# A change to a kernel

A Trainium2 kernel in raw Bass. Each change is traced through the code before it is run; then its result is given, and at the end why.

## The inputs

The reference program's inputs, by name, type and shape:

~~~text
L0_attn_x_bld: float32 [2, 1024, 128]
L0_attn_Wq: float32 [128, 16, 64]
L0_attn_Wkv_down: float32 [128, 32]
L0_attn_Wk_up: float32 [32, 16, 64]
L0_attn_Wv_up: float32 [32, 16, 64]
L0_attn_Wout: float32 [16, 64, 128]
L0_ffn_base_W: float32 [128, 128]
L0_ffn_base_b: float32 [128]
L0_ffn_shared_A: float32 [16, 128]
L0_ffn_shared_B: float32 [128, 16]
L0_ffn_routed_A: float32 [6, 16, 128]
L0_ffn_routed_B: float32 [6, 128, 16]
L0_ffn_router_W: float32 [6, 128]
L0_ffn_router_b: float32 [6]
L0_c: float32 [2, 128]
L0_wmod: float32 [128, 768]
L1_attn_in_proj_w: float32 [384, 128]
L1_attn_in_proj_b: float32 [384]
L1_attn_out_w: float32 [128, 128]
L1_attn_out_b: float32 [128]
L1_ffn_norm_w: float32 [128]
L1_ffn_w_macro: float32 [4, 128]
L1_ffn_w_micro: float32 [4, 2, 128]
L1_ffn_w1: float32 [8, 256, 128]
L1_ffn_w2: float32 [8, 128, 256]
L1_c: float32 [2, 128]
L1_wmod: float32 [128, 768]
~~~

## The kernel

This version passes the check below. Parts that the changes do not touch are left out, as marked.

~~~python
from contextlib import ExitStack
import numpy as np
import concourse.bass as bass
from concourse import mybir
F32 = mybir.dt.float32
F16 = mybir.dt.float16
BF16 = mybir.dt.bfloat16
ALU = mybir.AluOpType
ACT = mybir.ActivationFunctionType
AX = mybir.AxisListType
P = 128
B, L, D = 2, 1024, 128
T = B * L
NT = T // P
CH = 512
NC = T // CH
H0, C0, HD0 = 16, 32, 64
GR = 4
NG = B * H0 // GR
QB = L // P
# ... lines 21 to 23 left out
NEG = -1e30
LN_EPS = 1e-5
TILES = [
# ... lines 27 to 32 left out
]
NTL = len(TILES)
# ... lines 35 to 57 stand in the diff
UNITS = 2 * NC * E1
HALF = 2 * E1
# ... lines 60 to 64 left out
LATER_Q = [(n // 2, n % 2) for n in range(2, 2 * NG)]
def fills_of(k):
    return list(range(sum(SHARE[:k]), sum(SHARE[:k + 1])))
def later_q_of(k):
    return LATER_Q[2 * k:2 * k + 2]
def program(nc, a, out):
    with ExitStack() as ctx:
        def sb(name, shape, dt=F32):
            return ctx.enter_context(nc.sbuf_tensor(name, shape, dt))
        def sem(name):
            return ctx.enter_context(nc.semaphore(name))
        bank = [ctx.enter_context(nc.psum_tensor(f"bank{i}", [P, CH], F32)) for i in range(2)]
        stT = ctx.enter_context(nc.psum_tensor("stT", [P, 2, 2 * CH], F32))
# ... lines 78 to 84 stand in the diff
        xT = sb("xT", [P, T])
        xc = sb("xc", [P, T])
        sq = sb("sq", [P, T])
        rstd = sb("rstd", [P, T])
        hT = sb("hT", [P, T])
# ... lines 90 to 92 left out
        mod = sb("mod", [P, 2, 6, B])
# ... lines 94 to 102 left out
        earlier = sb("earlier", [P, E0, E0])
# ... lines 104 to 115 left out
        spread = sb("spread", [104, E1, P], F16)
        attn = ExitStack()
        def sa(name, shape, dt=F32):
            return attn.enter_context(nc.sbuf_tensor(name, shape, dt))
        wqT = sa("wqT", [HD0, H0, D])
# ... lines 121 to 131 stand in the diff
        q_lo0 = sa("q_lo0", [P, NG // 2, L], F16)
        q_hi = [q_hi0[:], xc[:].bitcast(F16).rearrange("p (g t) -> p g t", t=L)]
# ... lines 134 to 144 stand in the diff
        attn.close()
        lg = sb("lg", [P, NT, 12])
# ... lines 147 to 153 left out
        wxT = sb("wxT", [NR, T])
# ... lines 155 to 167 left out
        w1h = sb("w1h", [P, 2, E1 * F1], F16)
        w2h = sb("w2h", [P, 2, E1 * F1], F16)
        xnh = sb("xnh", [P, 2, T], F16)
        cT16 = sb("cT16", [104, T], F16)
        hid = sb("hid", [P, HB, 2 * CH])
        hidh = sb("hidh", [P, HH, 2, 2 * CH], F16)
        S = {n: sem(n) for n in (
# ... lines 175 to 186 stand in the diff
            "small_loaded", "w12_loaded", "consts_b", "logits", "exp_in", "exp_out", "weights_ready",
            "wx_turned", "wxT_ready", "low_product", "low_ready", "ffn_product", "ffn_ready", "x_ffn",
            "prep", "bias_product", "k_product", "k_biased", "hwin_ready", "q_product", "v_product", "q_ready", "k_ready",
            "v_ready", "s_product", "max_ready",
            "sub_ready", "exp_ready", "p_turned", "pT_ready", "o_product", "inv_ready",
            "o_ready", "att_product", "att_ready", "x_att",
            "w_hi", "w_lo", "dchain", "pchain")}
        E = {n: sem("e_" + n) for n in (
            "xn", "xn_hi", "xn_lo", "logits", "exp_in", "exp_out", "weights_ready", "cw_turned", "c_hi", "c_lo", "pre", "act",
            "hid_w", "hid_hi", "hid_lo_even", "hid_lo_odd", "y", "cb", "z")}
        x_final = sem("x_final")
# ... lines 198 to 207 stand in the diff
            return NC * k + (2 if name == "h" and k == 3 else 0) + v
        def next_half(u):
            g = u // HALF + 1
            return (g // 2, g % 2, u % HALF) if 0 <= u and g < 4 else (0, 0, -1)
        def need(eng, s, v):
            if not isinstance(v, int) or v > 0:
                eng.wait_ge(s, v)
        def windows(eng, body):
            def slot(j):
                body(j, lambda d: (j - d, (j - d) % 2) if 0 <= j - d < NT else None)
# ... lines 218 to 224 left out
        def shifted_pieces(c):
            b, at = c // 2, (c % 2) * CH
# ... lines 227 to 239 left out
        def _(sp):
            for c in range(NC):
                sp.dma_start(x_rows[:, 4 * c:4 * c + 4, :], x_dram[:, 4 * c:4 * c + 4, :]).then_inc(x_loaded[c], 16)
                if c == 0:
                    sp.dma_start(cT[:, 0, :], a["c0T"]).then_inc(S["c_loaded"], 16)
                    sp.dma_start(cT[:, 1, :], a["c1T"]).then_inc(S["c_loaded"], 16)
                if c == 1:
                    sp.dma_start(wmod[:, 0, :], a["wmod0"]).then_inc(S["c_loaded"], 16)
                    sp.dma_start(wmod[:, 1, :], a["wmod1"]).then_inc(S["c_loaded"], 16)
            sp.dma_start(wqT[:], a["wqT"]).then_inc(S["w_attn_loaded"], 16)
# ... lines 250 to 278 stand in the diff
            for c in range(NC):
                sp.wait_ge(S["out_rows"], c + 1)
                sp.dma_start(out_dram[:, 4 * c:4 * c + 4, :], x_rows[:, 4 * c:4 * c + 4, :]).then_inc(S["stored"], 16)
            sp.wait_ge(S["stored"], 16 * NC)
        @block.gpsimd
        def _(pool):
            pool.memset(identf[:], 0.0).then_inc(S["ident_step"], 1)
            pool.wait_ge(S["ident_step"], 1)
            pool.affine_select(out=identf[:], in_=identf[:], compare_op=ALU.not_equal, fill=1.0, base=0,
                               pattern=[[-1, P]], channel_multiplier=1).then_inc(S["ident_step"], 1)
# ... lines 289 to 302 stand in the diff
            pool.memset(wv_eo[:], 0.0).then_inc(W["pchain"], 1)
            pool.memset(ones_eo[:], 1.0).then_inc(W["pchain"], 1)
            pool.wait_ge(W["pchain"], 5)
            pool.affine_select(out=earlier[:], in_=earlier[:], compare_op=ALU.is_ge, fill=0.0, base=-1,
                               pattern=[[1, E0], [-1, E0]], channel_multiplier=0).then_inc(W["pchain"], 1)
            pool.affine_select(out=head_of[:], in_=head_of[:], compare_op=ALU.is_ge, fill=0.0, base=0,
                               pattern=[[-HD1, NH]], channel_multiplier=1).then_inc(W["pchain"], 1)
            pool.affine_select(out=spread[:], in_=spread[:], compare_op=ALU.not_equal, fill=1.0, base=0,
                               pattern=[[-1, E1], [0, P]], channel_multiplier=1).then_inc(W["pchain"], 1)
            pool.affine_select(out=ones_eo[:], in_=ones_eo[:], compare_op=ALU.is_ge, fill=0.0, base=0,
                               pattern=[[-WIN, 2], [0, HD1]], channel_multiplier=1).then_inc(W["pchain"], 1)
            pool.wait_ge(W["pchain"], 9)
            pool.affine_select(out=head_of[:], in_=head_of[:], compare_op=ALU.is_ge, fill=0.0, base=HD1 - 1,
                               pattern=[[HD1, NH]], channel_multiplier=-1).then_inc(W["pchain"], 1)
            pool.affine_select(out=spread[:], in_=spread[:], compare_op=ALU.not_equal, fill=1.0, base=-96,
                               pattern=[[-1, E1], [0, P]], channel_multiplier=1).then_inc(W["pchain"], 1)
            pool.affine_select(out=ones_eo[:], in_=ones_eo[:], compare_op=ALU.is_ge, fill=0.0, base=WIN - 1,
                               pattern=[[WIN, 2], [0, HD1]], channel_multiplier=-1).then_inc(W["pchain"], 1)
            pool.wait_ge(W["small_loaded"], 16 * 12)
# ... lines 322 to 359 stand in the diff
            pool.wait_ge(N["h"], norm_count(2, "h", h2_count))
            pool.wait_ge(W["k_biased"], NC)
            def window(j, stage):
                if stage(2):
                    i, q = stage(2)
                    need(pool, W["v_product"], i - 1)
                    pool.sem_inc(S["pool_passed"], 1)
                    pool.tensor_copy(hwin[:, q, :], hT[:, bass.ds(i * P, P)]).then_inc(W["hwin_ready"], 1)
                if stage(0):
                    i, q = stage(0)
                    need(pool, W["s_product"], i - 1)
                    pool.sem_inc(S["pool_passed"], 1)
# ... lines 372 to 383 left out
        def _(pe):
            mm = pe.matmul
# ... lines 386 to 398 left out
            def norm(k, x_ready, centre):
# ... lines 400 to 405 left out
                def var(c):
# ... lines 407 to 409 left out
                    mm(quad[2 + c % 2], mean_w[:], sq[:, c * CH:(c + 1) * CH], start=True, stop=True)\
                        .then_inc(N["var"], 1)
                for i in range(NC + 1):
                    if i < NC and centre:
                        mean(i)
# ... lines 415 to 421 stand in the diff
            pe.wait_ge(S["qk_ready"], 1)
            def latents(c):
                pe.wait_ge(N["h"], norm_count(0, "h", c + 1))
# ... lines 425 to 431 stand in the diff
                b = g // GR
                if n < 2:
                    pe.wait_ge(N["h"], norm_count(0, "h", c + 1))
                if n == 2:
                    pe.wait_ge(S["lat_ready"], NC)
                    pe.wait_ge(S["lat_top"], NC)
                if n >= 4:
                    pe.wait_ge(S["q_staged"], n - 3)
                mm(q_bank(n), qk[:, (g % GR) * P:(g % GR + 1) * P],
                   hT[:, b * L + c * CH:b * L + (c + 1) * CH], start=True, stop=True).then_inc(S["q_product"], 1)
            pe.wait_ge(N["ln"], norm_count(0, "ln", NC))
            queries(0, 0)
            queries(0, 1)
            for c in range(NC):
                latents(c)
            for i in range(NT):
                m = mm(bankY[:, i * C0:(i + 1) * C0], hT[:, i * P:(i + 1) * P], wkv[:, 0, :], start=True, stop=True)
            m.then_inc(S["latO_product"], 1)
            for g in range(H0 // GR):
                for j in range(GR):
                    h = GR * g + j
# ... lines 453 to 561 stand in the diff
            for i in range(NT):
                if i % 4 == 0:
                    pe.wait_ge(N["h"], norm_count(1, "h", i // 4 + 1))
                m = mm(bank[0][:, i * E0:(i + 1) * E0], hT[:, i * P:(i + 1) * P], rw[:], start=True, stop=True)
            m.then_inc(W["logits"], 1)
            lowb, outb = (bank[1], bankY), (bankM, bank[0])
            def low(c):
                if c >= 2:
                    pe.wait_ge(W["low_ready"], c - 1)
                mm(lowb[c % 2][0:NR, :], downT[:], hT[:, c * CH:(c + 1) * CH], start=True, stop=True)\
# ... lines 572 to 672 left out
            def logits(k, h):
                pe.wait_ge(E["xn"], NC * k + 2 * h + 2)
                need(pe, E["c_lo"], NC * k + 2 * h)
                for i in range(NT // 2):
                    at = (NT // 2 * h + i) * P
# ... lines 678 to 693 left out
            def first_product(u):
# ... lines 695 to 699 left out
                for f in range(2):
                    at = e * F1 + f * P
# ... lines 702 to 712 left out
            def second_product(u):
# ... lines 714 to 719 left out
                for n, (f, wp, hp) in enumerate([(f, *p) for f in range(2) for p in ((0, 0), (0, 1), (1, 0))]):
                    at = (2 * e + f) * P
# ... lines 722 to 764 left out
        def _(act):
            A = nc.scalar.activation
# ... lines 767 to 769 left out
            for c in range(NC):
                act.wait_ge(S["x_turned"], c + 1)
                A(xT[:, c * CH:(c + 1) * CH], quad[c], ACT.Copy).then_inc(S["xT_ready"], 1)
            def norm(k, eps, centre):
                for i in range(NC + 1):
                    if i < NC:
                        cs = slice(i * CH, (i + 1) * CH)
                        act.wait_ge(N["centred"], norm_count(k, "centred", i + 1))
                        A(sq[:, cs], xc[:, cs], ACT.Square).then_inc(N["squared"], 1)
                    if i >= 1:
                        cs = slice((i - 1) * CH, i * CH)
                        act.wait_ge(N["var"], norm_count(k, "var", i))
                        A(rstd[:, cs], quad[2 + (i - 1) % 2], ACT.Ln, bias=epsc[:, eps:eps + 1]).then_inc(N["ln"], 1)
                        act.wait_ge(N["ln"], norm_count(k, "ln", i))
                        A(rstd[:, cs], rstd[:, cs], ACT.Exp, scale=-0.5).then_inc(N["rstd"], 1)
            norm(0, 0, True)
            act.wait_ge(S["qk_product"], 1)
            A(qk[:], bank[0][:], ACT.Copy, scale=HD0 ** -0.5).then_inc(S["qk_ready"], 1)
# ... lines 788 to 794 stand in the diff
                act.wait_ge(S["q_product"], n + 1)
                A(q_hi[g // GR][:, g % GR, c * CH:(c + 1) * CH], q_bank(n), ACT.Copy).then_inc(S["q_hi_ready"], 1)
                if n >= 2:
                    need(act, S["q_lo_later"], n - 3)
                    A(q_stage[n % 2], q_bank(n), ACT.Copy).then_inc(S["q_staged"], 1)
            queries(0, 0)
# ... lines 801 to 854 stand in the diff
            act.wait_ge(W["w12_loaded"], 32)
            for dst, src in ((w1h, w1), (w2h, w2)):
                A(dst[:, 0, :], src[:], ACT.Copy, scale=UP).then_inc(W["w_hi"], 1)
            for c in range(NC):
                act.wait_ge(W["wx_turned"], c + 1)
                A(wxT[:, c * CH:(c + 1) * CH], quad[c][0:NR, :], ACT.Copy).then_inc(W["wxT_ready"], 1)
            outb = (bankM, bank[0])
            for c in range(NC):
# ... lines 863 to 865 left out
                A(ffn[:, c % 2, :], outb[c % 2][:], ACT.Identity, bias=bb[:]).then_inc(W["ffn_ready"], 1)
# ... lines 867 to 994 left out
        def _(dve):
# ... lines 996 to 1038 left out
            def latents(c):
                cs = slice(c * CH, (c + 1) * CH)
                dve.wait_ge(S["lat_hi"], c + 1)
                V.tensor_tensor(lat[64:96, cs], bank[c % 2][64:96, :], lat_hi[64:96, cs], ALU.subtract)\
                    .then_inc(S["lat_ready"], 1)
            def queries(g, c):
                n = 2 * g + c
                dve.wait_ge(S["q_hi_ready"], n + 1)
                cs = slice(c * CH, (c + 1) * CH)
                V.tensor_tensor(q_lo[g // GR][:, g % GR, cs], q_bank(n), q_hi[g // GR][:, g % GR, cs],
                                ALU.subtract).then_inc(S["q_lo_ready"], 1)
            queries(0, 0)
            queries(0, 1)
            for c in range(NC):
                latents(c)
            dve.wait_ge(S["vo_product"], 1)
# ... lines 1055 to 1106 stand in the diff
                ins.then_inc(W["dchain"], 1)
                dve.wait_ge(W["dchain"], chain2[0])
            def softmax_in(x, k):
                g, n = x.shape[2], x.shape[3]
                m = st[:, k, :, 0:g]
                then(V.tensor_reduce(m, x, AX.X, ALU.max))
                then(V.tensor_tensor(x, x, m.unsqueeze(3).broadcast_to([P, NT, g, n]), ALU.subtract))
# ... lines 1114 to 1230 left out
            HT = NT // 2
            lgh, prh = lg[:, 0:HT], pr[:, 0:HT]
            macro, micro = prh[:, :, 0:NGR], prh[:, :, NGR:12].rearrange("p t (g e) -> p t g e", e=2)
            stm, stu, best, den, first = st[:, 0, 0:HT, 0:1], st[:, 1, 0:HT], st[:, 2, 0:HT], st[:, 3, 0:HT], \
# ... lines 1235 to 1324 left out
            for u in range(UNITS):
                k, h, s = next_half(u - 1)
                at = u - 1
# ... lines 1328 to 1378 left out
~~~

## The check

Each version is built for the chip and then run in the instruction-level simulator with its race detector on. The run must end, and the outputs must be finite and agree with the reference within bounds. A version can fail by a data race, a semaphore race, a deadlock, NaN or inf, wrong values, a read of memory that it has not written, or a refusal by the build. The simulator fills memory that was never written with NaN and refuses most reads of bytes that still belong to an earlier tile.

## Change 1, to the kernel above

~~~diff
--- before.py
+++ after.py
@@ -35,23 +35,19 @@
 MASKED = {0: 0, 1: 1, 4: 2, 5: 3}
 SUB = 2 * NTL
 CHUNK_END = {1: 0, 5: 1}
-ROW_BLOCKS = [(7, 0, 2), (7, 3), (6, 1, 2), (6, 0, 3), (1, 4, 4), (5, 5)]
-assert sorted(i for step in ROW_BLOCKS for i in step) == [i for i in range(QB) for x in range(2)]
-def row_units():
-    units, share = [], []
-    for pair in range(GR // 2):
-        heads = [2 * pair] * QB
-        for step in ROW_BLOCKS:
-            for i in step:
-                units.append((heads[i], i))
-                heads[i] += 1
-            share.append(len(step))
-    return units, share
-UNITS_A, SHARE = row_units()
-NU = len(UNITS_A)
-NUH = NU * 2 // GR
-HEAD_FIRST = {j: min(n for n, u in enumerate(UNITS_A) if u[0] == j) for j in range(GR)}
-TURN_AT = (NTL, 1)
+BURSTS = [(6, 1), (5, 1), (6, 0), (7, 0), (7, 1), (4, 1), (1, 0), (2, 0), (3, 0), (4, 0), (5, 0), (0, 0)]
+NB = len(BURSTS)
+assert sorted(BURSTS) == [(i, h) for i in range(QB) for h in range(1 + (i >= 4))]
+PRE, EXTRA = NB + 2, (1, 3, 9, 11)
+STEPS = SUB * NG
+PROJECT = 6
+def bursts_of(t):
+    first = PRE + t + sum(x < t for x in EXTRA)
+    return [m for m in range(first, first + 1 + (t in EXTRA)) if m < NB * NG]
+def turn_of(t):
+    return next((m // NB for m in bursts_of(t - 1) if m % NB == NB - 1), None) if t else None
+def project_of(t):
+    return t // SUB - 1 if t % SUB == PROJECT and t >= SUB else None
 Q_LOTS = [(0, 1), (1, 2), (2, GR), (GR, NG)]
 FFN_NORMS = [(n, c) for ns, h in (((3, 4), 0), ((3, 4), 1), ((5,), 0), ((5,), 1)) for n in ns
              for c in (2 * h, 2 * h + 1)]
@@ -78,7 +74,11 @@
         bankY = ctx.enter_context(nc.psum_tensor("bankY", [P, CH], F32))
         bankM = ctx.enter_context(nc.psum_tensor("bankM", [P, CH], F32))
         quad = [stT[:, i // 2, (i % 2) * CH:(i % 2 + 1) * CH] for i in range(4)]
+        heads_max = stT[:].rearrange("p a (b t) -> p (a b) t", t=CH)
+        values_bank = (bankY, bankM)
         identf = sb("identf", [P, P])
+        identb = sb("identb", [P, P], BF16)
+        maskb = sb("maskb", [P, P], BF16)
         mean_w = sb("mean_w", [P, P])
         epsc = sb("epsc", [P, 2])
         x_rows = sb("x_rows", [P, NT, P])
@@ -121,11 +121,10 @@
         wkT = sa("wkT", [HD0, H0, C0])
         wvT = sa("wvT", [HD0, H0, C0])
         wo = sa("wo", [HD0, H0, D])
-        wkv = sa("wkv", [P, 3, C0])
+        wkv = sa("wkv", [P, GR, C0])
         qk = sa("qk", [P, H0 * C0])
         vo = sa("vo", [P, H0 // GR, D])
-        lat_hi = sa("lat_hi", [3 * C0, T], F16)
-        maskw = sa("maskw", [P, L], BF16)
+        lat_hi = sa("lat_hi", [P, T], F16)
         lat = sa("lat", [97, T], F16)
         latO = sa("latO", [P, NT, 2 * C0])
         q_hi0 = sa("q_hi0", [P, NG // 2, L], F16)
@@ -134,11 +133,11 @@
         q_lo = [q_lo0[:], sq[:].bitcast(F16).rearrange("p (g t) -> p g t", t=L)]
         q_st = sa("q_st", [97, B * H0, L], F16)
         probs = sa("probs", [P, 2, 2, 2 * CH])
+        part_max = sa("part_max", [P, 2, GR, QB])
         row_max = sa("row_max", [P, GR * QB])
-        neg_max = sa("neg_max", [2 * QB, 2, P], F16)
+        neg_max = sa("neg_max", [GR * QB, P], F16)
         y_raw = x_rows[:, 0:NT // 2, :].rearrange("p (c n) d -> p c (n d)", c=2)
         ln_sum = x_rows[:, NT // 2:NT, :].rearrange("p (c n) d -> p c (n d)", c=2)
-        y_part = rstd[:, 0:2 * CH].rearrange("p (v t) -> p v t", v=2)
         q_stage = [probs[:, r, 0, 0:CH] for r in range(2)]
         inv_sum = sa("inv_sum", [P, 2, CH])
         y_n = sa("y_n", [P, 2, CH])
@@ -175,12 +174,10 @@
             "c_loaded", "w_attn_loaded", "ident_step", "consts", "csil_step", "silu_ready", "mod_product",
             "gate_step", "x_turned", "xT_ready", "qk_product", "qk_ready", "vo_product", "vo_ready", "lat_product",
             "lat_hi", "lat_top", "lat_ready", "latO_product", "latO_ready", "q_product", "q_hi_ready", "q_lo_ready", "q_staged", "q_lo_later",
-            "scores_ready", "max_taken", "max_turned", "neg_max_ready",
-            "st_ready", "exp_done", "masked", "pv_done", "ln_done", "y_copied", "y_moved", "inv_ready", "y_n_ready",
+            "scores_ready", "max_taken", "row_max_ready", "max_turned", "max_placed", "neg_max_ready",
+            "st_ready", "exp_done", "masked", "pv_done", "ln_done", "y_moved", "inv_ready", "y_n_ready",
             "pool_passed", "proj_done", "x_updated", "out_turned", "out_rows", "stored")}
         x_loaded = [sem(f"x_loaded{c}") for c in range(NC)]
-        max_placed = [sem(f"max_placed{pair}") for pair in range(2)]
-        q_first = [sem(f"q_first{j}") for j in range(GR)]
         q_placed = [sem(f"q_placed{i}") for i in range(len(Q_LOTS))]
         N = {n: sem("n_" + n) for n in ("mean", "centred", "squared", "var", "ln", "rstd", "scaled", "h")}
         W = {n: sem("w_" + n) for n in (
@@ -198,10 +195,6 @@
         x_dram = a["x"].rearrange("b (n p) d -> p (b n) d", p=P)
         out_dram = out.rearrange("b (n p) d -> p (b n) d", p=P)
         block = ctx.enter_context(nc.Block())
-        def steps(eng, body):
-            for s in range(NG + 2):
-                at = [s - d for d in range(3)]
-                body(s, *(g // GR if 0 <= g < NG else None for g in at))
         def norm_count(k, name, v):
             if k >= 3 and name in ("squared", "var", "ln", "rstd"):
                 return NC * 3 + FFN_NORMS.index((k, v - 1)) + 1
@@ -250,29 +243,29 @@
             sp.dma_start(wkT[:], a["wkT"]).then_inc(S["w_attn_loaded"], 16)
             sp.dma_start(wvT[:], a["wvT"]).then_inc(S["w_attn_loaded"], 16)
             sp.dma_start(wo[:], a["wo"]).then_inc(S["w_attn_loaded"], 16)
-            for r in range(3):
+            for r in range(GR):
                 sp.dma_start(wkv[:, r, :], a["wkv"]).then_inc(S["w_attn_loaded"], 16)
             for dst, name in ((bwT, "bwT"), (downT, "downT"), (up, "up"), (rw, "rw"), (bb, "bb"), (wqkv, "wqkv"),
                               (bqkv, "bqkv"), (owT, "owT"), (ob, "ob"), (nw, "nw"), (wrT, "wrT")):
                 sp.dma_start(dst[:], a[name]).then_inc(W["small_loaded"], 16)
             sp.dma_start(rb[:], a["rb"].partition_broadcast(P)).then_inc(W["small_loaded"], 16)
-            for lot, (g0, g1) in enumerate(Q_LOTS):
+            def place_queries(lot):
+                g0, g1 = Q_LOTS[lot]
                 sp.wait_ge(S["q_hi_ready"], 2 * g1)
                 sp.wait_ge(*((S["q_lo_later"], 2 * g1 - 2) if lot else (S["q_lo_ready"], 2)))
                 bq, g2, g3 = g0 // GR, g0 % GR, g0 % GR + g1 - g0
                 for j in range(GR):
                     for row, src in ((0, q_hi), (C0, q_lo), (2 * C0, q_hi)):
                         sp.dma_start(q_st[row:row + C0, GR * g0 + j:GR * g1:GR, :],
-                                     src[bq][C0 * j:C0 * j + C0, g2:g3, :])\
-                            .then_inc(q_placed[lot] if lot else q_first[j], 16)
-            def body(s, bm, be, bp):
-                for pair, g, there in ((1, s - 1, be), (0, s, bm)):
-                    if there is not None:
-                        sp.wait_ge(S["neg_max_ready"], 2 * g + pair + 1)
-                        sp.dma_start(q_st[96:97, GR * g + 2 * pair:GR * g + 2 * pair + 2, :]
-                                     .rearrange("o j (i t) -> o (j i) t", t=P),
-                                     neg_max[:, pair, :]).then_inc(max_placed[pair], 16)
-            steps(sp, body)
+                                     src[bq][C0 * j:C0 * j + C0, g2:g3, :]).then_inc(q_placed[lot], 16)
+            place_queries(0)
+            place_queries(1)
+            for g in range(NG):
+                sp.wait_ge(S["neg_max_ready"], g + 1)
+                sp.dma_start(q_st[96:97, GR * g:GR * g + GR, :].rearrange("o j (i t) -> o (j i) t", t=P),
+                             neg_max[:]).then_inc(S["max_placed"], 16)
+                if g < 2:
+                    place_queries(2 + g)
             sp.wait_ge(S["x_updated"], 2 * NG)
             sp.dma_start(w1[:], a["w1"]).then_inc(W["w12_loaded"], 16)
             sp.dma_start(w2[:], a["w2"]).then_inc(W["w12_loaded"], 16)
@@ -289,14 +282,18 @@
             pool.memset(mean_w[:], 1.0 / D).then_inc(S["ident_step"], 1)
             pool.memset(epsc[:, 0:1], LN_EPS).then_inc(S["ident_step"], 1)
             pool.memset(epsc[:, 1:2], 1e-6).then_inc(S["ident_step"], 1)
-            pool.memset(maskw[:], 0.0).then_inc(S["consts"], 1)
-            pool.wait_ge(S["consts"], 1)
-            pool.affine_select(out=maskw[:, L - P:L], in_=maskw[:, L - P:L], compare_op=ALU.is_ge, fill=NEG, base=0,
+            pool.memset(maskb[:], 0.0).then_inc(S["consts"], 1)
+            pool.memset(identb[:], 0.0).then_inc(S["consts"], 1)
+            pool.wait_ge(S["consts"], 2)
+            pool.affine_select(out=identb[:], in_=identb[:], compare_op=ALU.not_equal, fill=1.0, base=0,
                                pattern=[[-1, P]], channel_multiplier=1).then_inc(S["consts"], 1)
-            pool.wait_ge(S["consts"], 2)
+            pool.affine_select(out=maskb[:], in_=maskb[:], compare_op=ALU.is_ge, fill=NEG, base=0,
+                               pattern=[[-1, P]], channel_multiplier=1).then_inc(S["consts"], 1)
+            pool.wait_ge(S["consts"], 4)
             pool.memset(lat[96:97, :], 1.0).then_inc(S["consts"], 1)
-            pool.wait_ge(S["consts"], 3)
+            pool.wait_ge(S["consts"], 5)
             pool.memset(latO[:, :, C0:2 * C0], 1.0).then_inc(S["consts"], 1)
+            pool.memset(part_max[:], -3e38).then_inc(S["consts"], 1)
             pool.memset(earlier[:], 1.0).then_inc(W["pchain"], 1)
             pool.memset(head_of[:], 1.0).then_inc(W["pchain"], 1)
             pool.memset(spread[:], 0.0).then_inc(W["pchain"], 1)
@@ -322,38 +319,38 @@
             wv = wqkv[:, 2 * D:3 * D].rearrange("p (n e k) -> p n e k", e=2, k=HD1)
             for e in range(2):
                 pool.tensor_copy(wv_eo[:, e, :, e * HD1:(e + 1) * HD1], wv[:, :, e, :]).then_inc(W["pchain"], 1)
-            def body(s, bm, be, bp):
-                def normalise(c, g):
-                    pool.wait_ge(S["inv_ready"], 2 * g + c + 1)
-                    pool.wait_ge(S["y_moved"], 4 * g + 3 + c)
-                    if g > 0:
-                        pool.wait_ge(S["proj_done"], 2 * (g - 1) + c + 1)
-                    pool.tensor_tensor(y_n[:, c, :], y_raw[:, c, :], inv_sum[:, c, :], ALU.mult)\
-                        .then_inc(S["y_n_ready"], 1)
-                for k in range(SUB):
-                    if s == 0:
-                        for g, c in later_q_of(k):
-                            n, cs = 2 * g + c, slice(c * CH, (c + 1) * CH)
-                            pool.wait_ge(S["q_staged"], n - 1)
-                            pool.tensor_tensor(q_lo[g // GR][:, g % GR, cs], q_stage[n % 2],
-                                               q_hi[g // GR][:, g % GR, cs], ALU.subtract)\
-                                .then_inc(S["q_lo_later"], 1)
-                    t = k % NTL
-                    if be is not None and t in MASKED:
-                        n = SUB * (s - 1) + k
-                        second = TILES[t][1][1][2]
-                        for x in range(2):
-                            pool.wait_ge(S["exp_done"], 4 * n + 3 + x)
-                            pool.sem_inc(S["pool_passed"], 1)
-                            tri = probs[:, k % 2, x, 0:2 * second].rearrange("p (u q) -> p u q", u=2)[:, :, 0:P]
-                            pool.affine_select(out=tri, in_=tri, compare_op=ALU.is_ge, fill=0.0, base=0,
-                                               pattern=[[0, 2], [1, P]], channel_multiplier=-1)\
-                                .then_inc(S["masked"], 1)
-                    if k == 0 and bp is not None:
-                        normalise(1, s - 2)
-                    if be is not None and k == NTL + 3:
-                        normalise(0, s - 1)
-            steps(pool, body)
+            def later_low(g, c):
+                n, cs = 2 * g + c, slice(c * CH, (c + 1) * CH)
+                pool.wait_ge(S["q_staged"], n - 1)
+                pool.tensor_tensor(q_lo[g // GR][:, g % GR, cs], q_stage[n % 2], q_hi[g // GR][:, g % GR, cs],
+                                   ALU.subtract).then_inc(S["q_lo_later"], 1)
+            def normalise(c, g):
+                pool.wait_ge(S["inv_ready"], 2 * g + c + 1)
+                pool.wait_ge(S["y_moved"], 4 * g + 3 + c)
+                if g > 0:
+                    pool.wait_ge(S["proj_done"], 2 * (g - 1) + c + 1)
+                pool.tensor_tensor(y_n[:, c, :], y_raw[:, c, :], inv_sum[:, c, :], ALU.mult)\
+                    .then_inc(S["y_n_ready"], 1)
+            def mask(t):
+                second = TILES[t % NTL][1][1][2]
+                for x in range(2):
+                    pool.wait_ge(S["exp_done"], 4 * t + 3 + x)
+                    pool.sem_inc(S["pool_passed"], 1)
+                    tri = probs[:, t % 2, x, 0:2 * second].rearrange("p (u q) -> p u q", u=2)[:, :, 0:P]
+                    pool.affine_select(out=tri, in_=tri, compare_op=ALU.is_ge, fill=0.0, base=0,
+                                       pattern=[[0, 2], [1, P]], channel_multiplier=-1)\
+                        .then_inc(S["masked"], 1)
+            for g, c in LATER_Q:
+                later_low(g, c)
+            for t in range(STEPS):
+                g, k = t // SUB, t % SUB
+                if k == 3 and g > 0:
+                    normalise(1, g - 1)
+                if k == 11:
+                    normalise(0, g)
+                if k % NTL in MASKED:
+                    mask(t)
+            normalise(1, NG - 1)
             pool.wait_ge(S["x_updated"], 2 * NG)
             pool.memset(wx[:, :, 0:R0], 1.0).then_inc(W["consts_b"], 1)
             pool.memset(cT16[0:96, :], 0.0).then_inc(W["consts_b"], 1)
@@ -415,7 +412,7 @@
                     if i >= 1:
                         var(i - 1)
             norm(0, lambda e, c: e.wait_ge(S["xT_ready"], c + 1), True)
-            pe.wait_ge(S["w_attn_loaded"], 16 * 7)
+            pe.wait_ge(S["w_attn_loaded"], 16 * 8)
             for h in range(H0):
                 m = mm(bank[0][:, h * C0:(h + 1) * C0], wqT[:, h, :], wkT[:, h, :], start=True, stop=True)
             m.then_inc(S["qk_product"], 1)
@@ -425,7 +422,7 @@
                 if c >= 2:
                     pe.wait_ge(S["lat_ready"], c - 1)
                     pe.wait_ge(S["lat_top"], c - 1)
-                mm(bank[c % 2][0:96, :], wkv[:].rearrange("p r c -> p (r c)"), hT[:, c * CH:(c + 1) * CH],
+                mm(bank[c % 2][:], wkv[:].rearrange("p r c -> p (r c)"), hT[:, c * CH:(c + 1) * CH],
                    start=True, stop=True).then_inc(S["lat_product"], 1)
             def queries(g, c):
                 n = 2 * g + c
@@ -453,109 +450,108 @@
                     m = mm(bankM[C0 * j:C0 * j + C0, g * D:(g + 1) * D], wvT[:, h, :], wo[:, h, :],
                            start=True, stop=True)
             m.then_inc(S["vo_product"], 1)
-            def body(s, bm, be, bp):
-                def fill(f):
-                    j, i = UNITS_A[f]
-                    n = NU * s + f
-                    if n < 2:
-                        if n == 0:
-                            pe.wait_ge(S["lat_ready"], NC)
-                            pe.wait_ge(S["lat_top"], NC)
-                    else:
-                        pe.wait_ge(S["max_taken"], n - 1)
-                    if s == 0 and f == HEAD_FIRST[j]:
-                        pe.wait_ge(q_first[j], 16 * 3)
-                    width = (i + 1) * P
-                    for k0 in range(0, width, CH):
-                        k1 = min(width, k0 + CH)
-                        m = mm(stT[:, n % 2, k0:k1], q_st[0:3 * C0, GR * s + j, i * P:(i + 1) * P],
-                               lat[0:3 * C0, bm * L + k0:bm * L + k1], start=True, stop=True)
-                    m.then_inc(S["scores_ready"], 1)
-                def turn_max(pair, g):
-                    pe.wait_ge(S["max_taken"], NU * g + NUH * (pair + 1))
-                    if g > 0 or pair > 0:
-                        pe.wait_ge(S["neg_max_ready"], 2 * g + pair)
-                    else:
-                        pe.wait_ge(S["vo_ready"], 1)
-                    if pair == 0 and bp is not None:
-                        pe.wait_ge(S["x_updated"], 2 * (s - 1))
-                    pe.transpose(bankM[0:2 * QB, 0:P], row_max[:, 2 * QB * pair:2 * QB * (pair + 1)], identf[:])\
-                        .then_inc(S["max_turned"], 1)
-                def scores_t(k, part):
-                    n = SUB * (s - 1) + k
-                    c, segs = TILES[k % NTL]
-                    if k % NTL == 0 and part == 0:
-                        pe.wait_ge(max_placed[k // NTL], 16 * s)
-                    kb, q0, at = segs[part]
+            def burst(m):
+                g, (i, half) = m // NB, BURSTS[m % NB]
+                bq, diag = g // GR, i // 4 == half
+                if m % NB == 0:
+                    pe.wait_ge(S["q_hi_ready"], 2 * g + 2)
+                if m == 0:
+                    pe.wait_ge(S["lat_hi"], NC)
+                    pe.wait_ge(S["q_lo_ready"], 2)
+                    pe.wait_ge(S["consts"], 7)
+                else:
+                    pe.wait_ge(S["max_taken"], m)
+                k0 = half * CH
+                width = min(CH, (i + 1) * P - k0)
+                for j in range(GR):
+                    r = slice(C0 * j, C0 * j + C0)
+                    last = mm(quad[j][:, 0:width], q_hi[bq][r, g % GR, i * P:(i + 1) * P],
+                              lat_hi[r, bq * L + k0:bq * L + k0 + width], start=True, stop=not diag)
+                if diag:
+                    for j in range(GR):
+                        last = mm(quad[j][:, width - P:width], identb[:], maskb[:], start=False, stop=True)
+                last.then_inc(S["scores_ready"], 1)
+            def turn_max(g):
+                pe.wait_ge(S["row_max_ready"], g + 1)
+                pe.transpose(quad[2][0:GR * QB, 0:P], row_max[:], identf[:]).then_inc(S["max_turned"], 1)
+            def project(g):
+                for c in range(2):
+                    pe.wait_ge(S["y_n_ready"], 2 * g + c + 1)
+                    mm(quad[c], vo[:, g % GR, :], y_n[:, c, :], start=True, stop=True).then_inc(S["proj_done"], 1)
+            def scores_t(t, part):
+                g, k = t // SUB, t % SUB
+                bq = g // GR
+                c, segs = TILES[k % NTL]
+                if k == 0 and part == 0:
+                    lot = next(i for i, (g0, g1) in enumerate(Q_LOTS) if g0 <= g < g1)
+                    pe.wait_ge(q_placed[lot], 16 * 3 * GR)
+                    pe.wait_ge(S["max_placed"], 16 * (g + 1))
+                kb, q0, at = segs[part]
+                for x in range(2):
+                    e = 4 * t + 2 * part + x
+                    if e >= 2:
+                        pe.wait_ge(S["exp_done"], e - 1)
+                    h = GR * g + 2 * (k // NTL) + x
+                    mm(bank[x][:, 0:CH - q0], lat[0:97, bq * L + kb * P:bq * L + (kb + 1) * P],
+                       q_st[0:97, h, c * CH + q0:(c + 1) * CH], start=True, stop=True).then_inc(S["st_ready"], 1)
+            def values(t, part):
+                g, k = t // SUB, t % SUB
+                bq, pair = g // GR, k // NTL
+                c, segs = TILES[k % NTL]
+                v = 4 * g + 2 * pair + c
+                if k % NTL in MASKED:
+                    if part == 0:
+                        pe.wait_ge(S["masked"], 16 * g + 8 * pair + 2 * MASKED[k % NTL] + 2)
+                else:
+                    pe.wait_ge(S["exp_done"], 4 * t + 2 * part + 2)
+                if part == 0 and segs[0][0] == 0 and v >= 2:
+                    pe.wait_ge(S["ln_done"], v - 1)
+                    pe.wait_ge(S["y_moved"], v - 1)
+                kb, q0, at = segs[part]
+                for o, rows in ((0, 2 * C0 * pair), (C0, 2 * C0 * (1 - pair))):
                     for x in range(2):
-                        e = 4 * n + 2 * part + x
-                        if e >= 2:
-                            pe.wait_ge(S["exp_done"], e - 1)
-                        h = GR * (s - 1) + 2 * (k // NTL) + x
-                        mm(bank[x][:, 0:CH - q0], lat[0:97, be * L + kb * P:be * L + (kb + 1) * P],
-                           q_st[0:97, h, c * CH + q0:(c + 1) * CH], start=True, stop=True)\
-                            .then_inc(S["st_ready"], 1)
-                def values(k, g, bg, part):
-                    n = SUB * g + k
-                    c, segs = TILES[k % NTL]
-                    t = k % NTL
-                    if t in MASKED:
-                        if part == 0:
-                            pe.wait_ge(S["masked"], 16 * g + 8 * (k // NTL) + 2 * MASKED[t] + 2)
-                    else:
-                        pe.wait_ge(S["exp_done"], 4 * n + 2 * part + 2)
-                    if part == 0 and segs[0][0] == 0:
-                        v = 4 * g + 2 * (k // NTL) + c
-                        if v > 0:
-                            pe.wait_ge(S["y_copied"], v)
-                    kb, q0, at = segs[part]
-                    for o, rows in ((0, 2 * C0 * (k // NTL)), (C0, 2 * C0 * (1 - k // NTL))):
-                        for x in range(2):
-                            r = rows + C0 * x
-                            m = mm(bankY[r:r + C0, q0:CH], latO[:, bg * QB + kb, o:o + C0],
-                                   probs[:, k % 2, x, at:at + CH - q0], start=(kb == 0), stop=(kb == 4 * c + 3))
-                    if part == 1:
-                        m.then_inc(S["pv_done"], 1)
-                def project(c):
-                    pe.wait_ge(S["y_n_ready"], 2 * (s - 2) + c + 1)
-                    if c == 0:
-                        if be is not None:
-                            pe.wait_ge(S["neg_max_ready"], 2 * s)
-                    else:
-                        pe.wait_ge(S["x_updated"], 2 * (s - 2) + 1)
-                    mm(bankM[:, :], vo[:, (s - 2) % GR, :], y_n[:, c, :], start=True, stop=True).then_inc(S["proj_done"], 1)
-                if bm is not None and s > 0:
-                    lot = next(i for i, (g0, g1) in enumerate(Q_LOTS) if g0 <= s < g1)
-                    pe.wait_ge(q_placed[lot], 16 * 3 * GR)
-                if s == 1:
-                    pe.wait_ge(S["consts"], 4)
-                    pe.wait_ge(S["q_staged"], 2 * NG - 2)
-                    pe.wait_ge(S["latO_ready"], 1)
-                at = 0
-                for k in range(SUB if bm is not None or be is not None else 5):
-                    before = (k - 1, s - 1, be) if k else (SUB - 1, s - 2, bp)
-                    if before[2] is None:
-                        before = None
-                    fl = list(range(at, at + SHARE[k])) if bm is not None else []
-                    at += SHARE[k]
-                    for part in range(2):
-                        if be is not None:
-                            scores_t(k, part)
-                        if part == 0:
-                            for pair, g, there in ((0, s, bm), (1, s - 1, be)):
-                                if there is not None and k == TURN_AT[pair]:
-                                    turn_max(pair, g)
-                        if fl:
-                            fill(fl.pop(0))
-                        if before:
-                            values(*before, part)
-                        if s == 0 and part < len(later_q_of(k)):
-                            queries(*later_q_of(k)[part])
-                    for f in fl:
-                        fill(f)
-                    if bp is not None and k in (2, 4):
-                        project(k // 2 - 1)
-            steps(pe, body)
+                        r = rows + C0 * x
+                        m = mm(values_bank[v % 2][r:r + C0, q0:CH], latO[:, bq * QB + kb, o:o + C0],
+                               probs[:, t % 2, x, at:at + CH - q0], start=(kb == 0), stop=(kb == 4 * c + 3))
+                if part == 1:
+                    m.then_inc(S["pv_done"], 1)
+            for m in range(PRE):
+                burst(m)
+                for q in later_q_of(m):
+                    queries(*q)
+                if m == NB - 1:
+                    turn_max(0)
+                    pe.wait_ge(S["neg_max_ready"], 1)
+            pe.wait_ge(S["q_staged"], 2 * NG - 2)
+            pe.wait_ge(S["lat_ready"], NC)
+            pe.wait_ge(S["latO_ready"], 1)
+            pe.wait_ge(S["vo_ready"], 1)
+            for t in range(STEPS + 1):
+                turned, projected = turn_of(t), project_of(t)
+                todo = bursts_of(t)
+                if t < STEPS:
+                    scores_t(t, 0)
+                if t > 0:
+                    values(t - 1, 0)
+                if turned is not None:
+                    turn_max(turned)
+                if projected is not None:
+                    if turned is None:
+                        pe.wait_ge(S["max_taken"], min(NB * NG, todo[0] if todo else NB * NG))
+                    project(projected)
+                if turned is None and projected is None and todo:
+                    burst(todo.pop(0))
+                if t < STEPS:
+                    scores_t(t, 1)
+                if t > 0:
+                    values(t - 1, 1)
+                if turned is not None:
+                    pe.wait_ge(S["neg_max_ready"], turned + 1)
+                if projected is not None:
+                    pe.wait_ge(S["x_updated"], 2 * projected + 2)
+                for m in todo:
+                    burst(m)
+            project(NG - 1)
             pe.wait_ge(S["x_updated"], 2 * NG)
             norm(1, lambda e, c: None, True)
             pe.wait_ge(W["small_loaded"], 16 * 12)
@@ -788,7 +784,7 @@
             def latents(c):
                 act.wait_ge(S["lat_product"], c + 1)
                 cs = slice(c * CH, (c + 1) * CH)
-                A(lat_hi[2 * C0:3 * C0, cs], bank[c % 2][2 * C0:3 * C0, :], ACT.Copy).then_inc(S["lat_hi"], 1)
+                A(lat_hi[:, cs], bank[c % 2][:], ACT.Copy).then_inc(S["lat_hi"], 1)
                 A(lat[0:2 * C0, cs], bank[c % 2][0:2 * C0, :], ACT.Copy).then_inc(S["lat_top"], 1)
             def queries(g, c):
                 n = 2 * g + c
@@ -801,54 +797,51 @@
             queries(0, 1)
             for c in range(NC):
                 latents(c)
-            def body(s, bm, be, bp):
-                if s == 1:
-                    act.wait_ge(S["q_lo_later"], 2 * NG - 2)
-                def exps(k):
-                    n = SUB * (s - 1) + k
-                    c, segs = TILES[k % NTL]
-                    if n >= 2:
-                        act.wait_ge(S["pv_done"], n - 1)
-                    for part, (kb, q0, at) in enumerate(segs):
-                        for x in range(2):
-                            act.wait_ge(S["st_ready"], 4 * n + 2 * part + x + 1)
-                            A(probs[:, k % 2, x, at:at + CH - q0], bank[x][:, 0:CH - q0], ACT.Exp)\
-                                .then_inc(S["exp_done"], 1)
-                def logs(pair, c, g):
-                    act.wait_ge(S["y_copied"], 4 * g + 2 * pair + c + 1)
-                    if pair == 0 and g > 0:
-                        act.wait_ge(S["y_n_ready"], 2 * (g - 1) + c + 1)
-                    here, there = (slice(2 * C0 * p, 2 * C0 * p + 2 * C0) for p in (pair, 1 - pair))
-                    A(ln_sum[here, c, :], y_part[there, c, :], ACT.Ln).then_inc(S["ln_done"], 1)
-                    A(y_raw[here, c, :], y_part[here, c, :], ACT.Copy).then_inc(S["y_moved"], 1)
-                    if pair == 1:
-                        act.wait_ge(S["ln_done"], 4 * g + 3 + c)
-                        if g > 0:
-                            act.wait_ge(S["y_n_ready"], 2 * (g - 1) + c + 1)
-                        A(inv_sum[:, c, :], ln_sum[:, c, :], ACT.Exp, scale=-1.0).then_inc(S["inv_ready"], 1)
-                for k in range(SUB):
-                    if be is not None:
-                        exps(k)
-                    if k == 0 and bp is not None:
-                        logs(1, 1, s - 2)
-                    if be is not None:
-                        if k == 2:
-                            logs(0, 0, s - 1)
-                        if k == NTL:
-                            logs(0, 1, s - 1)
-                        if k == NTL + 2:
-                            logs(1, 0, s - 1)
-                    if s == 0:
-                        for q in later_q_of(k):
-                            queries(*q)
-                    for pair, g, there in ((0, s, bm), (1, s - 1, be)):
-                        if there is not None and k == TURN_AT[pair]:
-                            act.wait_ge(S["max_turned"], 2 * g + pair + 1)
-                            if g > 0:
-                                act.wait_ge(max_placed[pair], 16 * g)
-                            A(neg_max[:, pair, :], bankM[0:2 * QB, 0:P], ACT.Copy, scale=-1.0)\
-                                .then_inc(S["neg_max_ready"], 1)
-            steps(act, body)
+            def exps(t, part):
+                kb, q0, at = TILES[t % NTL][1][part]
+                if part == 0 and t >= 2:
+                    act.wait_ge(S["pv_done"], t - 1)
+                for x in range(2):
+                    act.wait_ge(S["st_ready"], 4 * t + 2 * part + x + 1)
+                    A(probs[:, t % 2, x, at:at + CH - q0], bank[x][:, 0:CH - q0], ACT.Exp).then_inc(S["exp_done"], 1)
+            def log_sum(g, pair, c):
+                v = 4 * g + 2 * pair + c
+                act.wait_ge(S["pv_done"], SUB * g + NTL * pair + (2 if c == 0 else NTL))
+                if pair == 0 and g > 0:
+                    act.wait_ge(S["y_n_ready"], 2 * (g - 1) + c + 1)
+                here, there = (slice(2 * C0 * p, 2 * C0 * p + 2 * C0) for p in (pair, 1 - pair))
+                A(ln_sum[here, c, :], values_bank[v % 2][there, :], ACT.Ln).then_inc(S["ln_done"], 1)
+            def move_y(g, pair, c):
+                v = 4 * g + 2 * pair + c
+                here = slice(2 * C0 * pair, 2 * C0 * pair + 2 * C0)
+                A(y_raw[here, c, :], values_bank[v % 2][here, :], ACT.Copy).then_inc(S["y_moved"], 1)
+                if pair == 1:
+                    act.wait_ge(S["ln_done"], 4 * g + 3 + c)
+                    A(inv_sum[:, c, :], ln_sum[:, c, :], ACT.Exp, scale=-1.0).then_inc(S["inv_ready"], 1)
+            def negate_max(g):
+                act.wait_ge(S["max_turned"], g + 1)
+                if g > 0:
+                    act.wait_ge(S["max_placed"], 16 * g)
+                A(neg_max[:], quad[2][0:GR * QB, 0:P], ACT.Copy, scale=-1.0).then_inc(S["neg_max_ready"], 1)
+            for q in LATER_Q:
+                queries(*q)
+            negate_max(0)
+            act.wait_ge(S["q_lo_later"], 2 * NG - 2)
+            for t in range(STEPS):
+                g, k = t // SUB, t % SUB
+                done = {1: (g - 1, 1, 1), 3: (g, 0, 0), 7: (g, 0, 1), 9: (g, 1, 0)}.get(k)
+                if done and done[0] < 0:
+                    done = None
+                exps(t, 0)
+                if turn_of(t) is not None:
+                    negate_max(turn_of(t))
+                if done:
+                    log_sum(*done)
+                exps(t, 1)
+                if done:
+                    move_y(*done)
+            log_sum(NG - 1, 1, 1)
+            move_y(NG - 1, 1, 1)
             norm(1, 0, True)
             act.wait_ge(W["exp_in"], 1)
             A(pr[:, :, 0:E0], lg[:, :, 0:E0], ACT.Exp).then_inc(W["exp_out"], 1)
@@ -1055,52 +1048,34 @@
             V.tensor_copy(vo[:].rearrange("p g d -> p (g d)"), bankM[:]).then_inc(S["vo_ready"], 1)
             dve.wait_ge(S["latO_product"], 1)
             V.tensor_copy(latO[:, :, 0:C0], bankY[:].rearrange("p (n c) -> p n c", c=C0)).then_inc(S["latO_ready"], 1)
-            dve.wait_ge(S["consts"], 2)
-            def body(s, bm, be, bp):
-                def take(f):
-                    j, i = UNITS_A[f]
-                    n = NU * s + f
-                    width = (i + 1) * P
-                    pair = j // 2
-                    if f % NUH == 0 and s > 0:
-                        dve.wait_ge(S["max_turned"], 2 * s - 1 + pair)
-                    dve.wait_ge(S["scores_ready"], n + 1)
-                    V.tensor_tensor_reduce(out=stT[:, n % 2, 0:width], in0=stT[:, n % 2, 0:width],
-                                           in1=maskw[:, L - width:L], scale=1.0, scalar=-3e38, op0=ALU.add,
-                                           op1=ALU.max, accum_out=row_max[:, j * QB + i:j * QB + i + 1])\
-                        .then_inc(S["max_taken"], 1)
-                def copy_y(pair, c, g):
-                    v = 4 * g + 2 * pair + c
-                    dve.wait_ge(S["pv_done"], SUB * g + NTL * pair + (2 if c == 0 else NTL))
-                    if v >= 2:
-                        dve.wait_ge(S["ln_done"], v - 1)
-                        dve.wait_ge(S["y_moved"], v - 1)
-                    V.tensor_copy(y_part[:, c, :], bankY[:, :]).then_inc(S["y_copied"], 1)
-                def update(c):
-                    dve.wait_ge(S["proj_done"], 2 * (s - 2) + c + 1)
-                    cs = slice(bp * L + c * CH, bp * L + (c + 1) * CH)
-                    V.scalar_tensor_tensor(out=xT[:, cs], in0=bankM[:, :], scalar=mod[:, 0, 2, bp:bp + 1],
-                                           in1=xT[:, cs], op0=ALU.mult, op1=ALU.add).then_inc(S["x_updated"], 1)
-                at = 0
-                for k in range(SUB):
-                    fl = list(range(at, at + SHARE[k])) if bm is not None else []
-                    at += SHARE[k]
-                    for f in fl[:2]:
-                        take(f)
-                    if k == 0 and bp is not None:
-                        copy_y(1, 1, s - 2)
-                    if be is not None:
-                        if k == 2:
-                            copy_y(0, 0, s - 1)
-                        if k == NTL:
-                            copy_y(0, 1, s - 1)
-                        if k == NTL + 2:
-                            copy_y(1, 0, s - 1)
-                    for f in fl[2:]:
-                        take(f)
-                    if bp is not None and k in (2, 4):
-                        update(k // 2 - 1)
-            steps(dve, body)
+            dve.wait_ge(S["consts"], 7)
+            def take(m):
+                g, (i, half) = m // NB, BURSTS[m % NB]
+                width = min(CH, (i + 1) * P - half * CH)
+                dve.wait_ge(S["scores_ready"], m + 1)
+                V.tensor_reduce(part_max[:, half, :, i:i + 1], heads_max[:, :, 0:width], AX.X, ALU.max)\
+                    .then_inc(S["max_taken"], 1)
+                if m % NB == NB - 1:
+                    dve.wait_ge(S["max_taken"], m + 1)
+                    if g > 0:
+                        dve.wait_ge(S["max_turned"], g)
+                    V.tensor_tensor(row_max[:].rearrange("p (j i) -> p j i", j=GR), part_max[:, 0], part_max[:, 1],
+                                    ALU.max).then_inc(S["row_max_ready"], 1)
+            def update(g):
+                b = g // GR
+                for c in range(2):
+                    dve.wait_ge(S["proj_done"], 2 * g + c + 1)
+                    cs = slice(b * L + c * CH, b * L + (c + 1) * CH)
+                    V.scalar_tensor_tensor(out=xT[:, cs], in0=quad[c], scalar=mod[:, 0, 2, b:b + 1], in1=xT[:, cs],
+                                           op0=ALU.mult, op1=ALU.add).then_inc(S["x_updated"], 1)
+            for m in range(PRE):
+                take(m)
+            for t in range(STEPS):
+                if project_of(t) is not None:
+                    update(project_of(t))
+                for m in bursts_of(t):
+                    take(m)
+            update(NG - 1)
             chain2 = [0]
             def then(ins):
                 chain2[0] += 1
~~~

### Trace

1. Hunks in order.
 - Constants: `BURSTS`, `PRE`, `EXTRA`, `bursts_of`, `turn_of`, `project_of` replace the row units.
 - Memory: `heads_max` views stT and `values_bank` is (bankY, bankM). `identb`, `maskb` and `part_max` are new. `wkv` becomes [P,4,32], `lat_hi` 128 rows, `neg_max` [32,128]. `maskw` and `y_part` go.
 - Semaphores: `row_max_ready` and one `max_placed` arrive; `y_copied` and `q_first` go.
 - SP: four wkv loads, `place_queries`, one max DMA per group.
 - Pool: `consts` reaches 7; masks and normalise run in a flat loop.
 - PE: bursts into quad[0..3], the turn in quad[2], projection in quad[0..1], values in alternating banks.
 - ACT: wider `lat_hi`, logs straight from PSUM.
 - DVE: `take` by `tensor_reduce`, and `update` from quad.

2. Index functions. `MASKED`, `CHUNK_END` and the asserted burst list fit NTL=6, so SUB=12 and STEPS=96. BURSTS has 12 entries and the sorted list has 4+8=12. bursts_of(0)=[14], (1)=[15,16], (3)=[18,19], (9)=[25,26], (11)=[28,29], (12)=[30], (77)=[95], and nothing later. All 96 bursts occur once. m=23 falls at t=7, so turn_of(8)=1; then turn_of(18)=2, and turn_of(78)=7. Projections come at 18, 30, ... 90, with project(7) last. The printed `fills_of` still names `SHARE`, but only inside its body, and no printed line calls it.

3. Constants. Pool increments `consts` twice by memset, waits 2, twice by select, waits 4, then lat row 96 (5), latO (6), part_max (7). PE burst(0) and DVE both wait for 7, the full total. `maskb` keeps p-col>=0 and puts -1e30 elsewhere; identb.T @ maskb gives that at row q, column k, which is the causal mask. Zero times -1e30 is zero, so no NaN arises.

4. Latents. Four wkv DMAs plus four others make 16*8. The product has M=128 and fills the bank. ACT writes all of `lat_hi` and then lat 0:64; DVE subtracts rows 64:96. PE reuses the bank at c>=2 after `lat_ready` and `lat_top`, which cover both readers. The first burst waits `lat_hi` NC.

5. Burst legality. Operands start at partition 32j in both q_hi and lat_hi, K=32, and each row tile writes its own bank quad[j]. The Trainium skill's matmul page lists row tiles 0/32/64/96 and says that matmuls complete in program order, so the increment on the last one covers all four. The PSUM page warns about different row tiles in one bank; could the full-height mask matmul into quad[j] overlap? It uses all the row groups, the j tile's included, and is issued after it; no two independent row strips share a bank. `start=False` adds where the first product set the bits. The stopping matmul does not write the columns before width-P, but the values accumulation already stops on a narrower range than it starts.

6. Widths. (6,1): 896-512=384, diagonal in the last 128 columns. (6,0): 512, not diagonal. (1,0): 256, diagonal. `heads_max` has shape [P,4,512] in the order of quad. The reduction writes [P,4,1]. Part 1 for i<4 is never reduced and stays -3e38 from the memset. An operand over four PSUM banks is allowed, by the errata page's note on reading multiple banks. Only the high fp16 parts enter the maximum; the same number is subtracted through row 96 from numerator and denominator, so the small difference cancels.

7. Reuse of stT. burst(m) waits `max_taken` m, so the previous reduction has finished. At m=11 DVE waits `max_taken` 12 before combining. Could take(12) overwrite `part_max` while the combine reads it? PE waits `neg_max_ready` 1 before burst(12), and that follows `max_turned` and `row_max_ready`. Bursts 24 and 36 likewise follow the wait after their turns. Row_max rewriting waits `max_turned` g.

8. t=18: turn_max(2) waits `row_max_ready` 3, which follows burst 35. The turn uses quad[2] and the projection quad[0] and quad[1], so ACT and DVE read separate banks. Burst 36 is held until `neg_max_ready` 3 and `x_updated` 2. DVE does update(0) before take(36), the PE's order. At t=90 there is no turn, and the wait is `max_taken` 96. No overlap.

9. Deadlock question at t=18: PE issues scores_t(18,0), values(17,0), turn, project, scores_t(18,1). ACT runs exps(18,0), then negate, then exps(18,1). scores_t(18,1) needs `exp_done` 73 and then 74, met by exps(18,0). project(0) needs `y_n_ready` 2, from Pool at t=15, which needs ACT's move at t=13. No cycle. In the prologue ACT does all LATER_Q before negate_max(0); PE issues them within bursts 0..6, before turn_max(0), and Pool's later_low frees the stages. SP's place_queries(1) needs only n<=3. No cycle there either.

10. SP counts. Each lot has 12 DMAs, 192 in total, and PE waits 192. `max_placed` g+1 can only be in flight after ACT has waited 16*g, so two DMAs never share it. `neg_max` rows are j*8+i, the same as row_max columns, and the destination is (j i).

11. Values banks. v=4g+2pair+c. PE starts v after `ln_done` and `y_moved` reach v-1, covering v-2. ACT reads v=4g at k=3, PE needs it at step 7; v=4g+1 at k=7, needed at 9; v=4g+2 at k=9, needed at 13; v=4g+3 at next k=1, needed at step 15. All come earlier. log_sum waits pv_done 12g+2, +6, +8, +12, each the end of its chunk, while PE writes the other bank. The first use of bankM follows `vo_ready`, of bankY `latO_ready`.

12. ln_sum, inv_sum and y_raw. With `y_copied` gone, could a rewrite meet Pool's read? log_sum at pair 0 waits `y_n_ready` 2(g-1)+c+1 and ACT's later writes follow it. Normalise(1,g) waits y_moved 4g+4. The inverse waits ln_done 4g+3+c. y_n waits `proj_done`. The last trip: values(95) at step 96 gives pv_done 96, then log_sum, move, normalise(1,7), project(7), update(7). It ends.

13. Exps and q stages. scores_t e waits `exp_done` e-1; exps(t) waits pv_done t-1 for slot t%2; masked counts reach 16 per group. PE waits `q_staged` 14 before the first scores and ACT waits q_lo_later 14 before overwriting probs. q_bank's definition is left out; its waits (`lat_ready`, `q_staged`) and the old interleaving with stT fills indicate banks outside stT for n>=2. The first two products are finished with by `q_hi_ready` 2 and `q_lo_ready` 2 before burst(0).

14. Space. The attention phase changes by +512+256+128-2048-256 bytes, a loss. After `attn.close()` only identb and maskb add 512 bytes; that total cannot be formed from the printed lines.

15. Weighing. No fault was found. The riskiest new access is DVE's four-bank reduction over stT with bursts, turns and projections sharing those banks; `pe.wait_ge(S["max_taken"], m)` and the waits on `neg_max_ready` and `x_updated` close it. The remaining doubts are 512 bytes of later space and the builder's view of row tile 96. The forecast is a pass.

Verdict before the run: it passes the check (chance of passing: 80 in 100).

### Result

The version passed the check. It also gave the right result on a Trainium2 chip.

## Why change 1 passed

A near version failed with a data race:

~~~text
PsumBankConflict: PSUM bank conflict (core 0): DVE READ(stT) and the earlier PE WRITE(stT) both use PSUM bank 4, partitions 0-31, and nothing orders them: the earlier instruction is PE instruction #368 and engine DVE is only synchronized with PE instructions through #361.
Prior Instruction I-1355 :  PE Matmult wait:S[row_max_ready]>=2 out=[dt.float32@stT_set+1024:[[2048, 32], [1, 128]]] in=[dt.float32@identf_set:[[128, 128], [1, 128]], dt.float32@row_max_set:[[32, 128], [1, 32]]] start_tensor_calc=True stop_tensor_calc=True is_transpose=True tile_size=(128, 32) tile_position=(0, 0)  update:S[max_turned]++1
[cut]
~~~

From that version to this one:

~~~diff
--- before.py
+++ after.py
@@ -39,5 +39,5 @@
 NB = len(BURSTS)
 assert sorted(BURSTS) == [(i, h) for i in range(QB) for h in range(1 + (i >= 4))]
-PRE, EXTRA = NB + 2, (1, 3, 7, 9)
+PRE, EXTRA = NB + 2, (1, 3, 9, 11)
 STEPS = SUB * NG
 PROJECT = 6
~~~

The fragile place is `turn_max`. It writes `quad[2]`, which is inside the stT range that `take` reads, and waits only for `S["row_max_ready"]`. That wait covers takes up to the group's last burst, and nothing later.

So no next-group burst may be issued before the turn. With `EXTRA = (1, 3, 9, 11)`, `bursts_of(7)` is [23]. At t=8 the PE turns group 1, skips the early burst because `turned` is set, waits `pe.wait_ge(S["neg_max_ready"], turned + 1)`, and only then issues burst 24.

With `(1, 3, 7, 9)`, `bursts_of(7)` is [23, 24]. Burst 24 goes out in the trailing `for m in todo` loop of t=7, before the turn at t=8. Its reduction waits for `scores_ready` 25, while the transpose needs only `row_max_ready` 2, which take 23 leads to. Neither orders the other.

The message shows that transpose: wait `row_max_ready`>=2, output at stT+1024, which is `quad[2]`, against a DVE read of stT. The DVE instruction is cut; it is likely take 24. The deciding rule is the message's: a shared bank and partitions with nothing ordering the accesses. The PSUM page of the Trainium skill names the same hazard for a matmul write against a VectorE read. The near version on a chip: not run.

The trace in hindsight. The forecast was right. Steps 2 and 7 decided it: step 2 placed m=23 at t=7 and the turn at t=8, and step 7 put burst 24 after the wait on `neg_max_ready`. Step 13 rested on the left-out definition of `q_bank`, and step 5's remark about the values `stop` range on the left-out TILES. Step 14 could not form the later space total. The passing build settles the space doubt and the operands at row tile 96; the right result on the chip shows that the bursts from row tiles at 0, 32, 64 and 96 into separate banks work there.

To carry over. When a hand-made schedule lets one engine's work for the next group share PSUM banks with this group's closing transpose, list the items per step around each group boundary and check that none of the next group's is issued between the last one and the transpose, unless a wait covers its reader.
